# A change to a kernel

A Trainium2 kernel in raw Bass. Each change is traced through the code before it is run; then its result is given, and at the end why.

## The inputs

From the reference program:

~~~python
kernel_name = 'mk_conv_seq_d4_conv_nhwc768_r4_a6371a'
~~~

The reference program's inputs, by name, type and shape:

~~~text
x: float32 [4, 16, 16, 192]
L0_conv_norm1_g: float32 [192]
L0_conv_norm1_b: float32 [192]
L0_conv_qkv_w: float32 [192, 576]
L0_conv_qkv_b: float32 [576]
L0_conv_proj_w: float32 [192, 192]
L0_conv_proj_b: float32 [192]
L0_conv_rel_pos_h: float32 [27, 16]
L0_conv_rel_pos_w: float32 [27, 16]
L0_conv_norm2_g: float32 [192]
L0_conv_norm2_b: float32 [192]
L0_conv_mlp_w1: float32 [192, 768]
L0_conv_mlp_b1: float32 [768]
L0_conv_mlp_w2: float32 [768, 192]
L0_conv_mlp_b2: float32 [192]
L1_conv_wq: float32 [192, 576]
L1_conv_bq: float32 [576]
L1_conv_wk: float32 [192, 576]
L1_conv_bk: float32 [576]
L1_conv_wv: float32 [192, 576]
L1_conv_bv: float32 [576]
L1_conv_rel_pos_0: float32 [31, 48]
L1_conv_rel_pos_1: float32 [31, 48]
L1_conv_wo: float32 [576, 192]
L1_conv_bo: float32 [192]
L1_conv_ln1_scale: float32 [192]
L1_conv_ln1_offset: float32 [192]
L1_conv_ln2_scale: float32 [192]
L1_conv_ln2_offset: float32 [192]
L1_conv_w1: float32 [192, 768]
L1_conv_b1: float32 [768]
L1_conv_w2: float32 [768, 192]
L1_conv_b2: float32 [192]
L2_conv_g1: float32 [192]
L2_conv_beta1: float32 [192]
L2_conv_w_qkv: float32 [192, 576]
L2_conv_b_qkv: float32 [576]
L2_conv_w_proj: float32 [192, 192]
L2_conv_b_proj: float32 [192]
L2_conv_rel_pos_h: float32 [27, 16]
L2_conv_rel_pos_w: float32 [27, 16]
L2_conv_g2: float32 [192]
L2_conv_beta2: float32 [192]
L2_conv_w_fc1: float32 [192, 768]
L2_conv_b_fc1: float32 [768]
L2_conv_w_fc2: float32 [768, 192]
L2_conv_b_fc2: float32 [192]
L3_conv_w1: float32 [2, 8, 24, 24]
L3_conv_b1: float32 [2, 8, 24]
L3_conv_w2: float32 [2, 8, 24, 24]
L3_conv_b2: float32 [2, 8, 24]
~~~

## The kernel

This version passes the check below. Parts that the changes do not touch are left out, as marked.

~~~python
from contextlib import ExitStack
import numpy as np
import concourse.bass as bass
from concourse import mybir
F32 = mybir.dt.float32
F32R = mybir.dt.float32r
ALU = mybir.AluOpType
ACT = mybir.ActivationFunctionType
AX = mybir.AxisListType
NB, IMG, C = 4, 16, 192
TOK = IMG * IMG
NT = NB * TOK
TILES = NT // 128
CK = C // 2
HEADS, HALF = 12, 6
FF = 4 * C
FM = FF // 128
BIG = 2.0 ** 100
EDGE = 14
INNER = EDGE * EDGE
HALF_IN = INNER // 2
RIGHT = IMG * (IMG - EDGE)
BORDER = IMG * IMG - INNER
EDGES = 2 * BORDER
FIRST_EDGE = NB * INNER
PAD_KEYS = INNER - (IMG - EDGE) ** 2
FIRST_PAD = FIRST_EDGE + EDGES
PROBS = 2 * FIRST_EDGE + 2 * EDGES + 4 * EDGES
WINDOWS = 6
FREQ = IMG // 2 + 1
MODES = IMG * FREQ
MT = MODES // 2
NBLK, BS = 8, C // 8
SHRINK = 0.01
class Layer:
    def __init__(self, index, head_dim, window, eps, gelu):
        self.index, self.hd, self.win, self.eps, self.gelu = index, head_dim, window, eps, gelu
        self.pads = IMG % window != 0
        self.dim = HEADS * head_dim
        self.scale = head_dim ** -0.5
        self.per_chunk = CK // head_dim
        self.chunks = HEADS // self.per_chunk
        self.slot = 32 if head_dim == 16 else 64
        self.vcol = 32 if head_dim == 16 else 49
        self.per_group = 128 // self.slot
        self.groups = HEADS // self.per_group
        self.rel = 2 * window - 1
# ... lines 48 to 51 left out
        self.tiles = 1 if head_dim == 16 else 2
        self.ring = 6 if head_dim == 16 else 4
        parts = 2 if self.tiles == 1 else 1
        self.rel_row = 3 * head_dim if self.tiles == 1 else head_dim
        self.mask_row = self.rel_row + 2 * parts * window
        self.max_row = self.mask_row + (WINDOWS + 2 if self.pads else 0)
        self.rows = self.max_row + 2
        self.depth = (self.rows,) if self.tiles == 1 else (2 * head_dim + 2 * window, self.rows)
        self.aug_dmas = 3 if self.tiles == 1 else 6
        self.score_banks, self.unit_banks = ((2, 3, 4), (5,)) if self.tiles == 1 else ((2, 3), (4, 5))
        self.units = 6 if self.pads else 4
        self.pv_steps = 5 if self.pads else 4
        self.max_units = 6 if self.pads else 4
        self.max_rows = 120 if self.pads else 128
        self.max_cols = 20 if self.pads else 16
        self.max_dmas = 2 if self.pads else 1
        self.per_pair = 4 if self.tiles == 1 else 8
LAYERS = [Layer(0, 16, 14, 1e-5, ACT.Gelu), Layer(1, 48, 16, 1e-5, ACT.Gelu_apprx_tanh),
          Layer(2, 16, 14, 1e-6, ACT.Gelu)]
def border():
    right = [(y, x, 0 if y < EDGE else 2) for y in range(IMG) for x in range(EDGE, IMG)]
    return right + [(y, x, 1) for y in range(EDGE, IMG) for x in range(EDGE)]
def key_constants(L):
    w, parts = L.win, 2 if L.tiles == 1 else 1
    n = L.keys if L.pads else TOK
    hot = np.zeros((w, parts, 2, n), np.float32)
    masks = np.zeros((WINDOWS + 2 if L.pads else 0, n), np.float32)
    ones = np.ones((2, n), np.float32)
    def place(j, kh, kw):
        hot[w - 1 - kh, :, 0, j] = 1
        hot[w - 1 - kw, :, 1, j] = 1
# ... lines 83 to 107 left out
def query_masks():
    m = np.zeros((WINDOWS + 2, NT), np.float32)
    for b in range(NB):
        for i, (_, _, window) in enumerate(border()):
            j = edge_queries(b // 2).start + b % 2 * BORDER + i
            m[:WINDOWS, j] = -BIG
            m[b % 2 * 3 + window, j] = 0
            m[WINDOWS, j] = -BIG if window == 0 else 0
            m[WINDOWS + 1, j] = -BIG if window == 1 else 0
    return m
def edge_queries(k):
    return slice(FIRST_EDGE + k * EDGES, FIRST_EDGE + (k + 1) * EDGES)
def edge_keys(k):
    at = FIRST_EDGE + k * (EDGES + PAD_KEYS)
    return slice(at, at + EDGES)
def inner_keys(b, part=None):
    if part is None:
        return slice(b * INNER, (b + 1) * INNER)
    return slice(b * INNER + part * HALF_IN, b * INNER + (part + 1) * HALF_IN)
def pad_keys_of(pc):
    half = PAD_KEYS // 2
    return slice(FIRST_PAD + pc * half, FIRST_PAD + (pc + 1) * half)
def fourier():
    pos = np.arange(IMG)
    h, w, kh, kw = np.meshgrid(pos, pos, pos, np.arange(FREQ), indexing="ij")
    ang = 2 * np.pi * ((h * kh + w * kw) % IMG) / IMG
    cos, sin = np.cos(ang).reshape(TOK, MODES) / IMG, np.sin(ang).reshape(TOK, MODES) / IMG
    weight = np.tile(np.where((np.arange(FREQ) == 0) | (np.arange(FREQ) == FREQ - 1), 1.0, 2.0), IMG)
    fwd = np.concatenate([cos, -sin], 1)
    inv = np.stack([(cos * weight).T, (-sin * weight).T])
    fwd = fwd.reshape(2, 128, 2 * MODES).transpose(1, 0, 2)
    inv = inv.reshape(2, 2, MT, TOK).transpose(2, 1, 0, 3)
    return np.ascontiguousarray(fwd, np.float32), np.ascontiguousarray(inv, np.float32)
class Count:
    def __init__(self, nc, ctx, name, per_layer, step=1):
        self.sem = ctx.enter_context(nc.semaphore(name))
        self.base = [sum(per_layer[:i]) for i in range(len(per_layer) + 1)]
        self.step = step
    def at(self, layer, i):
        return self.sem, self.step * (self.base[layer] + i + 1)
SLOTS = max(L.ring for L in LAYERS)
MAX_BANK, TR_BANK, O_BANK = (0, 1), 5, (6, 7)
def alternate(main, extra):
    taken = 0
    for i, step in enumerate(main):
        yield step, False
        while taken * len(main) < (i + 1) * len(extra):
            yield extra[taken], True
            taken += 1
def spread(main, extra):
    return [step for step, _ in alternate(main, extra)] if main else extra
def chunk_units(c):
    return [(kind, c, u) for kind in ("q", "k", "rh", "rw") for u in range(2)]
def first_chunk(L, heads):
    early = [("q", 0, 0)] if L.pads else [("q", 0, 0), ("k", 0, 0)]
    out = [(*unit, 4 + k) for k, unit in enumerate(early)]
    out.append(("turn", 0, 1, 2))
    out += [(*unit, k % 4) for k, unit in enumerate(u for u in chunk_units(0) if u not in early)]
    out += [("aug", h, 0, 0) for h in range(heads)]
    return out + [("v", t, 0, 4 + 2 * (t % 2)) for t in range(L.vtiles)]
def windowed_attention(L):
    out = first_chunk(L, L.ring)
    units = chunk_units(1)
    ahead = 3
    for h in range(ahead):
        out += [(*unit, 2 + k % 2) for k, unit in enumerate(units[2 * h:2 * h + (2 if h < 2 else 4)])]
        out += [("max", h, k, 0) for k in range(L.max_units)]
        if h:
            out.append(("maxT", h - 1, 0, 0))
    late = []
    for h in range(HEADS):
        beside = {k: [] for k in range(L.units)}
        if h + ahead - 1 < HEADS:
            beside[1].append(("maxT", h + ahead - 1, 0, 0))
        for k, step in late:
            beside[k].append(step)
        late = []
        if h >= 2:
            pair = h // 2 * 2 - 2
            values = [("pv", pair, k, 0) for k in range(L.pv_steps)]
            for k, step in zip((1, 3, 5), values[:3]) if h % 2 == 0 else zip((1, 3), values[3:]):
                beside[k].append(step)
            if h % 2 and (pair + 2) % L.per_group == 0:
                g = pair // L.per_group
                beside[4] += [("copy_o", g, 0, 0), ("sums", g, 0, 0)]
                late = [(3, ("inverse", g, 0, 0)), (5, ("divide", g, 0, 0))]
        for k in range(L.units):
            out.append(("scores", h, k, 0))
            if k == L.units - 1 and h + L.ring < HEADS:
                out.append(("aug", h + L.ring, 0, 0))
            if h + ahead < HEADS:
                out.append(("max", h + ahead, k, 0))
            out += beside[k]
    out += [step for _, step in late]
    g = L.groups - 1
    out += [("pv", HEADS - 2, k, 0) for k in range(L.pv_steps)]
    return out + [("copy_o", g, 0, 0), ("sums", g, 0, 0), ("inverse", g, 0, 0), ("divide", g, 0, 0)]
def whole_attention(L):
    out = []
    upfront = L.tiles
    out += first_chunk(L, L.per_chunk)
    units = [unit for c in range(1, L.chunks) for unit in chunk_units(c)]
    beside = [(*unit, 2 + k % 2) for k, unit in enumerate(units[:4 * L.tiles])]
    units = units[4 * L.tiles:]
    out += beside[:2 * L.tiles]
    out += [("max", 0, k, 0) for k in range(4)] + [("max", 1, 0, 0), ("maxT", 0, 0, 0)]
    out += [("max", 1, k, 0) for k in range(1, 4)] + [beside[2 * L.tiles], ("maxT", 1, 0, 0)]
    out += beside[2 * L.tiles + 1:]
    if L.tiles == 2:
        out += [("aug", h, 0, 0) for h in range(L.per_chunk, 2 * L.per_chunk)]
    waiting = list(range(upfront * L.per_chunk, HEADS))
    ready, scored = upfront * L.per_chunk, 0
    def lay_out_heads():
        while waiting and waiting[0] < ready and waiting[0] - L.ring < scored:
            out.append(("aug", waiting.pop(0), 0, 0))
    finished = []
    for h in range(0, HEADS, 2):
        main = [("scores", a, k, 0) for a in (h, h + 1) for k in range(L.units)]
        main += [("pv", h, k, 0) for k in range(NB)]
        maxima = []
        if h + 2 < HEADS:
            maxima = [("max", a, k, 0) for a in (h + 2, h + 3) for k in range(4)] + [("maxT", h + 3, 0, 0)]
            maxima.insert(5, ("maxT", h + 2, 0, 0))
        mine, units = units[:L.per_pair], units[L.per_pair:]
        extra = [(*unit, L.unit_banks[k % len(L.unit_banks)]) for k, unit in enumerate(mine)]
        first = L.tiles - 1 if h else 4
        fill = extra[:first] + spread(maxima[:6], extra[first:]) + maxima[6:]
        for k, part in enumerate(finished):
            fill.insert(min(1 + 3 * k, len(fill)), part)
        for step, filled in alternate(main, fill):
            if not filled:
                out.append(step)
                if step[0] == "scores" and step[2] == L.units - 1:
                    scored = step[1] + 1
                    lay_out_heads()
            else:
                out.append(step)
                if step[0] == "rw" and step[2] == 1:
                    ready = (step[1] + 1) * L.per_chunk
                    lay_out_heads()
        if (h + 2) % L.per_group == 0:
            g = h // L.per_group
            out.append(("copy_o", g, 0, 0))
            out.append(("sums", g, 0, 0))
            finished = [("inverse", g, 0, 0), ("divide", g, 0, 0)]
        else:
            finished = []
    out += finished
    assert not units and not waiting
    return out
def attention_steps(L):
    n = L.index
    out = []
    if n == 0:
# ... lines 262 to 277 left out
def all_steps():
    for L in LAYERS:
        for step, i, u, bank in attention_steps(L):
            if step in ("next_ln", "next_turn"):
                yield LAYERS[L.index + 1], step[5:], i, u, bank
            else:
                yield L, step, i, u, bank
def build(nc, io, out):
    with ExitStack() as ctx:
        _build(nc, ctx, io, out)
def _build(nc, ctx, io, out):
    def sb(where, name, shape, dt=F32):
        return where.enter_context(nc.sbuf_tensor(name, shape, dt))
    def count(name, per_layer, step=1):
        return Count(nc, ctx, name, per_layer, step)
    X = sb(ctx, "X", [128, TILES, C])
    XNOS = sb(ctx, "XNOS", [128, TILES * C])
    XN = XNOS[:, :].rearrange("p (t c) -> p t c", t=TILES)
    OS = XNOS[:, 0:NT].rearrange("p (k t) -> p k t", k=2)
    XT = sb(ctx, "XT", [CK, 2, NT])
    IDN = sb(ctx, "IDN", [128, 128])
    STAT = sb(ctx, "STAT", [128, TILES, 6])
    MV = sb(ctx, "MV", [128, TILES, 2])
    STD = sb(ctx, "STD", [128, TILES])
    RSTD = sb(ctx, "RSTD", [128, TILES])
    EPS = sb(ctx, "EPS", [128, 2])
    WQKV = sb(ctx, "WQKV", [CK, 2, 3 * max(L.dim for L in LAYERS)])
    COL = [sb(ctx, f"COL{L.index}", [128, 8 + 2 * L.chunks + FM]) for L in LAYERS]
    SKB = [sb(ctx, f"SKB{L.index}", [CK, L.chunks]) for L in LAYERS]
    VB = [sb(ctx, f"VB{L.index}", [128, L.dim]) for L in LAYERS]
    B2 = [sb(ctx, f"B2_{L.index}", [128, C]) for L in LAYERS]
    RB = [sb(ctx, f"RB{L.index}", [CK, 2, L.rel, L.per_chunk]) for L in LAYERS]
    PS = ctx.enter_context(nc.psum_tensor("PS", [128, 8, 512], F32))
    mem = []
    for L in LAYERS:
# ... lines 313 to 317 left out
        rw = L.per_chunk * L.win
# ... lines 319 to 348 left out
    spectral.enter_context(nc.sbuf_tensor("under_mlp", [128, 11000], F32))
    FW = sb(spectral, "FW", [128, 2, 2 * MODES])
    GI = sb(spectral, "GI", [MT, 2, 2, TOK])
    WS = sb(spectral, "WS", [CK, 2, 2, 2, CK])
# ... lines 353 to 356 left out
    XF = sb(spectral, "XF", [CK, 2, 2, NB * MODES])
    O1 = sb(spectral, "O1", [CK, 2, 2, NB * MODES])
    O2 = sb(spectral, "O2", [MT, 2, NB, 2, 2, CK])
    SH = sb(spectral, "SH", [MT, 2, 2, 2 * C])
    Y = sb(spectral, "Y", [128, TILES, C])
    spectral.close()
    def per(f):
        return [f(L) for L in LAYERS] + [0]
    dve_step = ctx.enter_context(nc.semaphore("dve_step"))
# ... lines 366 to 392 left out
    rh_hi_done, rw_hi_done = count("rh_hi_done", two), count("rw_hi_done", two)
    one = per(lambda L: L.chunks)
    q_hi, q_lo, k_hi, k_lo = (count(x, one) for x in ("q_hi", "q_lo", "k_hi", "k_lo"))
    aug_in = [count(f"aug_in{r}", per(lambda L: L.aug_dmas * len(range(r, HEADS, L.ring)) * (r < L.ring)), 16)
              for r in range(SLOTS)]
    max_psum = count("max_psum", per(lambda L: HEADS * L.max_units))
    max_done = count("max_done", per(lambda L: HEADS * L.max_units))
    max_hi, max_lo = count("max_hi", [HEADS] * 3 + [0]), count("max_lo", [HEADS] * 3 + [0])
    maxT_psum = count("maxT_psum", [HEADS] * 3 + [0])
    maxT_done = count("maxT_done", [HEADS] * 3 + [0])
    max_row_in = [count(f"max_row_in{p}", per(lambda L: HALF * L.max_dmas), 16)
                  for p in (0, 1)]
    scores_psum = count("scores_psum", per(lambda L: HEADS * L.units))
    probs_done = count("probs_done", per(lambda L: HEADS * L.units))
    pv_done = count("pv_done", per(lambda L: HEADS // 2 * L.pv_steps))
    o_copied = count("o_copied", per(lambda L: 2 * L.groups))
    one_group = per(lambda L: L.groups)
    sums_in, inv_stored, inv_in = (count(x, one_group, 16) for x in ("sums_in", "inv_stored", "inv_in"))
    sums_inv = count("sums_inv", one_group)
    o_done = count("o_done", per(lambda L: 2 * L.groups))
    proj_psum = count("proj_psum", [TILES] * 3 + [0])
    x_mid = count("x_mid", [TILES] * 3 + [0])
# ... lines 415 to 428 left out
    def aug_at(L, h):
        return aug_in[h % L.ring].at(L.index, (h // L.ring + 1) * L.aug_dmas - 1)
    def max_row_at(L, h):
        return max_row_in[h % 2].at(L.index, (h // 2 + 1) * L.max_dmas - 1)
    def chunk_read(L, c):
        return [aug_at(L, h) for h in range(c * L.per_chunk, (c + 1) * L.per_chunk)]
    def inverses(L, g):
        return io["inverses"][g * L.per_group:(g + 1) * L.per_group, :]
    def values(L, t, h):
        return mem[L.index]["V"][0:v_rows(L, t), t, h * L.vcol:h * L.vcol + L.slot]
    def image(ap):
        return ap.rearrange("r (b y x) -> r b y x", b=NB, y=IMG)
    def by_window(ap, b=NB):
        first = b * INNER
        edges = ap[:, first:first + b * BORDER].rearrange("r (b e) -> r b e", b=b)
        return (ap[:, 0:first].rearrange("r (b y x) -> r b y x", b=b, y=EDGE),
                edges[:, :, 0:RIGHT].rearrange("r b (y x) -> r b y x", y=IMG),
                edges[:, :, RIGHT:].rearrange("r b (y x) -> r b y x", x=EDGE))
    def by_place(ap):
        return ap[:, :, 0:EDGE, 0:EDGE], ap[:, :, :, EDGE:], ap[:, :, EDGE:, 0:EDGE]
# ... lines 449 to 468 left out
    def v_rows(L, t):
        return 128 if not L.pads else HALF_IN if t < 2 * NB else EDGES
    def raw(ap):
        return ap.bitcast(F32) if ap.dtype == F32R else ap
    block = ctx.enter_context(nc.Block())
    @block.sync
    def _(sp):
# ... lines 476 to 480 left out
        def load_wqkv(n):
            sp.dma_start(WQKV[:, :, 0:3 * LAYERS[n].dim], io[f"wqkv{n}"]).then_inc(wqkv_in.sem, 16)
        def load_constants(L):
            n, m = L.index, mem[L.index]
# ... lines 485 to 499 left out
        def load_proj(n):
            sp.dma_start(mem[n]["WP"][:, :, :], io[f"wp{n}"]).then_inc(wp_in.sem, 16)
        load_wqkv(0)
        for L in LAYERS:
            n = L.index
            for dst, src in ((RB[n][:, :, :, :], io[f"rb{n}"]), (VB[n][:, :], io[f"vb{n}"].partition_broadcast(128)),
                             (B2[n][:, :], io[f"b2_{n}"].partition_broadcast(128)),
                             (COL[n][:, :], io[f"col{n}"]))[:3 if n == 0 else 4]:
# ... lines 508 to 510 left out
        for L, step, h, u, bank in all_steps():
            n, m = L.index, mem[L.index]
            if step == "aug":
                s, c, i = h % L.ring, h // L.per_chunk, h % L.per_chunk
                if h >= L.ring:
                    sp.wait_ge(*scores_psum.at(n, L.units * (h - L.ring + 1) - 1))
                hd, end = L.hd, L.tiles - 1
                mine = slice(i * hd, (i + 1) * hd)
                sp.wait_ge(*q_lo.at(n, c))
                if L.pads:
                    moves = [(m["QA"][0:3 * hd, 0, s, :], m["QHL"][mine, :, :])]
                else:
                    moves = [(m["QA"][0:2 * hd, 0, s, :], m["QHL"][mine, :, :]),
                             (m["QA"][0:hd, end, s, :], m["QHL"][mine, 0, :])]
                for dst, src in moves:
                    sp.dma_start(raw(dst), raw(src)).then_inc(aug_in[s].sem, 16)
                sp.wait_ge(*k_lo.at(n, c))
                if L.pads:
                    moves = [(m["KA"][0:3 * hd, 0, s, :], m["KHL"][mine, :, :])]
                else:
                    twice = m["KHL"][mine, 0, :].unsqueeze(1).broadcast_to([hd, 2, L.keys])
                    moves = [(m["KA"][0:2 * hd, 0, s, :], twice), (m["KA"][0:hd, end, s, :], m["KHL"][mine, 1, :])]
                for dst, src in moves:
                    sp.dma_start(raw(dst), raw(src)).then_inc(aug_in[s].sem, 16)
# ... lines 535 to 539 left out
                else:
                    moves = [(m["QA"][2 * hd:2 * hd + 2 * L.win, 0, s, :], m["REL"][i::L.per_chunk, 0, :]),
                             (m["QA"][L.rel_row:L.mask_row, 1, s, :], m["REL"][i::L.per_chunk, 1, :])]
                for dst, src in moves:
                    sp.dma_start(raw(dst), raw(src)).then_inc(aug_in[s].sem, 16)
            elif step == "maxT":
                s, p = h % L.ring, h % 2
                row = m["QA"][L.max_row:L.rows, L.tiles - 1, s, :]
                sp.wait_ge(*maxT_done.at(n, h))
                if L.pads:
                    moves = [(row[:, 0:FIRST_EDGE], m["NR"][0:4 * NB, p, 0:HALF_IN]),
                             (row[:, FIRST_EDGE:], m["NR"][4 * NB:, p, :])]
                else:
                    moves = [(row, m["NR"][:, p, :])]
                for dst, src in moves:
                    sp.dma_start(raw(dst), raw(src)).then_inc(max_row_in[p].sem, 16)
            elif step == "scores" and h == HEADS - 3 and u == 0:
                for wait in chunk_read(L, L.chunks - 1):
                    sp.wait_ge(*wait)
                sp.dma_start(m["W1"][:, :, :], io[f"w1_{n}"]).then_inc(mlp_in.sem, 16)
                sp.dma_start(m["W2"][:, :, :], io[f"w2_{n}"]).then_inc(mlp_in.sem, 16)
            elif step == "sums":
                sp.wait_ge(*o_copied.at(n, 2 * h + 1))
                if h:
                    sp.wait_ge(*sums_inv.at(n, h - 1))
                sp.dma_start(m["SUMS"][:, 0, :], OS[L.hd::L.slot, :, :]).then_inc(sums_in.sem, 16)
            elif step == "inverse":
                sp.wait_ge(*sums_inv.at(n, h))
                sp.dma_start(inverses(L, h).rearrange("g (p c) -> (g p) c", p=L.slot), m["SUMS"][:, 1, :])\
                    .then_inc(inv_stored.sem, 16)
            elif step == "divide":
                if h == 0 and L.pads:
                    sp.wait_ge(*k_lo.at(n, L.chunks - 1))
                sp.wait_ge(*inv_stored.at(n, h))
                sp.dma_start(m["OT"][:, h, :], inverses(L, h).unsqueeze(1).broadcast_to([L.per_group, L.slot, NT]))\
                    .then_inc(inv_in.sem, 16)
            elif step == "proj" and h == 0 and u == 0:
                if n + 1 < len(LAYERS):
                    sp.wait_ge(*rw_done.at(n, 2 * L.chunks - 1))
                    load_wqkv(n + 1)
            elif step == "ln" and h == 1 and u == 1:
# ... lines 581 to 598 left out
    def _(pool):
        def prepare(L):
            n, m = L.index, mem[L.index]
            if n:
                pool.wait_ge(*x_mid.at(n - 1, TILES - 1))
            nc.gpsimd.memset(m["HL"][:, :, :].bitcast(F32), 0.0).then_inc(hl_zero.sem, 1)
            v = m["V"][:, :, 0:HEADS * L.vcol].rearrange("p t (h d) -> p t h d", h=HEADS)
            for t in range(L.vtiles):
                if L.vcol > L.hd + 1:
                    nc.gpsimd.memset(v[:, t, :, L.hd + 1:], 0.0)
                if L.slot > L.vcol:
                    nc.gpsimd.memset(m["V"][:, t, HEADS * L.vcol:], 0.0)
                ins = nc.gpsimd.memset(v[:, t, :, L.hd:L.hd + 1], 1.0)
            ins.then_inc(v_ones.sem, 1)
            if L.pads:
                pool.wait_ge(*const_in.at(0, 10))
                nc.gpsimd.memset(m["BV"][:, :, L.hd + 1:], 0.0)
                nc.gpsimd.memset(m["BV"][:, :, L.hd:L.hd + 1], 1.0)
                nc.gpsimd.tensor_copy(m["BV"][:, :, 0:L.hd],
                                      VB[n][0:L.pc, :].rearrange("p (h d) -> p h d", h=HEADS))\
                    .then_inc(pad_values.sem, 1)
        prepare(LAYERS[0])
        for L, step, i, u, bank in all_steps():
            n, m = L.index, mem[L.index]
            if step == "k" and u == 1 or step == "q" and u == 1 and not L.pads:
                part, done, hi_done, lo_done = (m["QHL"], q_done, q_hi, q_lo) if step == "q" else \
                    (m["KHL"], k_done, k_hi, k_lo)
                if i:
                    for wait in chunk_read(L, i - 1):
                        pool.wait_ge(*wait)
                pool.wait_ge(*done.at(n, 2 * i + 1))
# ... lines 630 to 655 left out
        pool.wait_ge(*spectral_in.at(3, 4))
        nc.gpsimd.tensor_scalar(W1N[:, :, :], WS[:, 0, :, 1, :], -1.0, None, ALU.mult).then_inc(w_prep.sem, 1)
        nc.gpsimd.tensor_copy(W2S[:, :, 0, :, :], WS[:, 1, :, :, :])
        nc.gpsimd.tensor_copy(W2S[:, :, 1, 1, :], WS[:, 1, :, 0, :]).then_inc(w_prep.sem, 1)
        nc.gpsimd.tensor_scalar(W2S[:, :, 1, 0, :], WS[:, 1, :, 1, :], -1.0, None, ALU.mult).then_inc(w_prep.sem, 1)
        for u in range(8):
            pool.wait_ge(*s2_biased.at(3, u))
# ... lines 663 to 667 left out
    def _(act):
        act.wait_ge(*first_in.at(0, 2))
        for L, step, i, u, bank in all_steps():
            n, m = L.index, mem[L.index]
            if step == "ln":
                s, tiles = i, slice(4 * u, 4 * u + 4)
                e = 1 if L.eps == 1e-6 else 0
                act.wait_ge(*mean_var.at(n, 2 * s + u))
                nc.scalar.activation(STD[:, tiles], MV[:, tiles, 1], ACT.Sqrt, bias=EPS[:, e:e + 1])\
                    .then_inc(std_done.sem, 1)
            elif step == "turn":
                s = i
                g = COL[n][0:CK, 4 * s:4 * s + 4]
                for k in range(2):
                    act.wait_ge(*xt_psum.at(n, 4 * s + 2 * u + k))
                    nc.scalar.activation(XT[:, k, u * 512:(u + 1) * 512], PS[0:CK, bank + k, :], ACT.Identity,
                                         scale=g[:, k:k + 1], bias=g[:, 2 + k:3 + k]).then_inc(xt_done.sem, 1)
            elif step in ("q", "k"):
                if i and u == 0:
                    act.wait_ge(*psum_of["rw"].at(n, 2 * (i - 1) + 1))
                    act.wait_ge(*(q_lo if step == "q" else k_lo).at(n, i - 1))
                act.wait_ge(*psum_of[step].at(n, 2 * i + u))
                dst = m[step][:, u * 512:(u + 1) * 512]
                if step == "q":
                    nc.scalar.activation(dst, PS[0:CK, bank, :], ACT.Identity, bias=COL[n][0:CK, 8 + i:9 + i])\
                        .then_inc(q_done.sem, 1)
                else:
                    if i == 0 and u == 0:
                        act.wait_ge(*skb_done.at(n, 0))
                    pieces = [(dst, PS[0:CK, bank, :])]
                    if L.pads and u == 1:
# ... lines 699 to 704 left out
            elif step in ("rh", "rw"):
                act.wait_ge(*psum_of[step].at(n, 2 * i + u))
                if i and u == 0:
                    for wait in chunk_read(L, i - 1):
                        act.wait_ge(*wait)
                for dst, src in rel_views(L, m, step, u, bank, 0):
                    ins = nc.scalar.activation(dst, src, ACT.Copy)
                ins.then_inc((rh_hi_done if step == "rh" else rw_hi_done).sem, 1)
            elif step == "scores":
                h, k = i, u
                j = L.units * h + k
                bank = L.score_banks[j % len(L.score_banks)]
                if L.pads:
                    if h >= 4:
                        act.wait_ge(*pv_done.at(n, L.pv_steps * (h // 2 - 2) + min(k, 4)))
                    size, at, wide = ((HALF_IN, 2 * k * INNER, 2 * INNER) if k < 4 else
                                      (EDGES, 2 * FIRST_EDGE, 2 * EDGES) if k == 4 else
                                      (L.pc, 2 * FIRST_EDGE + 2 * EDGES, 4 * EDGES))
                    dst, src = m["PT"][0:size, h % 4, at:at + wide], PS[0:size, bank, 0:wide]
                else:
                    if h >= 2:
                        act.wait_ge(*pv_done.at(n, L.pv_steps * (h // 2 - 1) + 2 * (k // 2) + 1))
                    dst, src = m["PT"][:, h % 2, k % 2, (k // 2) * 512:(k // 2 + 1) * 512], PS[:, bank, :]
                act.wait_ge(*scores_psum.at(n, j))
                nc.scalar.activation(dst, src, ACT.Exp).then_inc(probs_done.sem, 1)
            elif step == "copy_o":
                act.wait_ge(*pv_done.at(n, (i + 1) * L.per_group // 2 * L.pv_steps - 1))
                if i:
                    act.wait_ge(*o_done.at(n, 2 * i - 1))
                elif L.pads:
                    act.wait_ge(*q_lo.at(n, L.chunks - 1))
                for k in range(2):
                    pieces = [(OS[:, k, :], PS[:, O_BANK[k], :])]
                    if L.pads:
                        pieces = zip(by_place(OS[:, k, :].rearrange("p (b y x) -> p b y x", b=2, y=IMG)),
                                     by_window(PS[:, O_BANK[k], :], 2))
                    for dst, src in pieces:
                        ins = nc.scalar.activation(dst, src, ACT.Copy)
                    ins.then_inc(o_copied.sem, 1)
            elif step == "gelu":
                j = FM * u + i
                act.wait_ge(*up_psum.at(n, j))
                b1 = 8 + 2 * L.chunks + i
                nc.scalar.activation(m["HT"][:, i, u * 512:(u + 1) * 512], PS[:, bank, :], L.gelu,
                                     bias=COL[n][:, b1:b1 + 1]).then_inc(gelu_done.sem, 1)
        act.wait_ge(*spectral_in.at(3, 4))
        for u in range(0, 8, 2):
            b, cc = divmod(u, 2)
            act.wait_ge(*fwd_psum.at(3, u))
            nc.scalar.activation(XF[:, cc, :, b * MODES:(b + 1) * MODES],
                                 PS[0:CK, u, 0:2 * MODES].rearrange("p (r m) -> p r m", r=2), ACT.Copy)\
                .then_inc(fwd_done.sem, 1)
        for u in range(8):
            cc, r, half = u // 4, u // 2 % 2, u % 2
            act.wait_ge(*s1_psum.at(3, u))
            nc.scalar.activation(O1[:, cc, r, half * 2 * MODES:(half + 1) * 2 * MODES], PS[0:CK, u, 0:2 * MODES],
                                 ACT.Relu, bias=SB1[:, cc, r:r + 1]).then_inc(s1_done.sem, 1)
    @block.vector
    def _(dve):
        steps = [0]
        def link(ins):
            steps[0] += 1
            ins.then_inc(dve_step, 1)
            dve.wait_ge(dve_step, steps[0])
        dve.wait_ge(*first_in.at(0, 2))
        for L, step, i, u, bank in all_steps():
# ... lines 771 to 796 left out
            elif step == "v":
# ... lines 798 to 801 left out
                dve.wait_ge(*v_psum.at(n, t))
                nh, rows = HEADS if L.hd == 16 else HEADS // 2, v_rows(L, t)
                v = m["V"][0:rows, t, 0:HEADS * L.vcol].rearrange("p (h d) -> p h d", h=HEADS)
                for g in range(HEADS // nh):
                    ins = nc.vector.tensor_tensor(
                        v[:, g * nh:(g + 1) * nh, 0:L.hd],
                        PS[0:rows, bank + g, 0:nh * L.hd].rearrange("p (h d) -> p h d", h=nh),
                        VB[n][0:rows, g * nh * L.hd:(g + 1) * nh * L.hd].rearrange("p (h d) -> p h d", h=nh), ALU.add)
                ins.then_inc(v_done.sem, 1)
            elif step == "q" and i == 0 and u == 0:
                if n:
                    dve.wait_ge(*const_in.at(0, 10))
                nc.vector.tensor_scalar(SKB[n][:, :], COL[n][0:CK, 8 + L.chunks:8 + 2 * L.chunks], L.scale,
                                        None, ALU.mult).then_inc(skb_done.sem, 1)
            elif step == "q" and u == 1 and L.pads:
                if i:
                    for wait in chunk_read(L, i - 1):
                        dve.wait_ge(*wait)
                dve.wait_ge(*q_done.at(n, 2 * i + 1))
                src = by_place(image(m["q"]))
                hi, lo = by_window(m["QHL"][:, 0, :]), by_window(m["QHL"][:, 1, :])
# ... lines 823 to 830 left out
            elif step == "k" and u == 0 and L.pads:
                if i:
                    dve.wait_ge(*k_lo.at(n, i - 1))
                nc.vector.tensor_scalar(m["k"][:, FIRST_PAD:FIRST_PAD + PAD_KEYS],
                                        COL[n][0:CK, 8 + L.chunks + i:9 + L.chunks + i].broadcast_to([CK, PAD_KEYS]),
                                        L.scale, None, ALU.mult).then_inc(pad_keys.sem, 1)
            elif step in ("rh", "rw"):
                hi_done, done = (rh_hi_done, rh_done) if step == "rh" else (rw_hi_done, rw_done)
# ... lines 839 to 842 left out
            elif step == "max":
# ... lines 844 to 851 left out
                else:
                    dst, src = nm[0:EDGES, 4 + u:5 + u], PS[0:EDGES, bank, 0:EDGES + PAD_KEYS]
                nc.vector.tensor_reduce(dst, src, AX.X, ALU.max, negate=True).then_inc(max_done.sem, 1)
                if u == L.max_units - 1:
                    if h == 0:
# ... lines 857 to 897 left out
        def shrink(u):
            b, mt = divmod(u, 2)
            dve.wait_ge(*s2_clamped.at(3, u))
            view = "p (c r k) -> p r c k"
            nc.vector.tensor_tensor(O2[:, mt, b, :, :, :], SH[:, 0, u % 2, :].rearrange(view, c=2, r=2),
                                    SH[:, 1, u % 2, :].rearrange(view, c=2, r=2), ALU.subtract)\
                .then_inc(s2_done.sem, 1)
# ... lines 905 to 918 left out
    def _(pe):
        free_by = {}
        def claim(bank, event):
            if bank in free_by:
                pe.wait_ge(*free_by[bank])
            free_by[bank] = event
        def mm(dst, lhsT, rhs, start, stop, loose=False):
            return nc.tensor.matmul(dst, lhsT, rhs, start=start, stop=stop, skip_group_check=loose)
        pe.wait_ge(*first_in.at(0, 2))
        for L, step, i, u, bank in all_steps():
# ... lines 929 to 1011 left out
            elif step == "scores":
# ... lines 1013 to 1031 left out
                elif k == NB:
                    for e in range(2):
                        last = mm(PS[0:EDGES, bank, e * EDGES:(e + 1) * EDGES],
                                  m["KA"][0:L.rows, 0, s, edge_keys(e)],
                                  m["QA"][0:L.rows, 0, s, edge_queries(e)], True, True)
                else:
                    for pc in range(2):
                        last = mm(PS[0:L.pc, bank, pc * 2 * EDGES:(pc + 1) * 2 * EDGES],
                                  m["KA"][0:L.rows, 0, s, pad_keys_of(pc)],
                                  m["QA"][0:L.rows, 0, s, FIRST_EDGE:NT], True, True)
                last.then_inc(scores_psum.sem, 1)
            elif step == "pv":
                pair = (i, i + 1)
                if i % L.per_group == 0 and u == 0:
                    for k in range(2):
                        claim(O_BANK[k], o_copied.at(n, 2 * (i // L.per_group) + k))
                if i == 0 and u == 0:
                    pe.wait_ge(*v_done.at(n, L.vtiles - 1))
                o = {(h, k): PS[h % L.per_group * L.slot:(h % L.per_group + 1) * L.slot, O_BANK[k], :]
                     for h in pair for k in range(2)}
                if not L.pads:
                    b = u
                    pe.wait_ge(*probs_done.at(n, L.units * (i + 1) + 2 * (u // 2) + 1))
                    for kc in range(2):
                        for h in pair:
                            last = mm(o[h, b // 2][:, (b % 2) * TOK:(b % 2 + 1) * TOK], values(L, 2 * b + kc, h),
                                      m["PT"][:, h % 2, kc, b * TOK:(b + 1) * TOK],
                                      b % 2 == 0 and kc == 0, kc == 1, True)
                elif u < NB:
                    b = u
                    pe.wait_ge(*probs_done.at(n, L.units * (i + 1) + u))
                    for kc in range(2):
                        at = (2 * b + kc) * INNER
                        for h in pair:
                            last = mm(o[h, b // 2][:, (b % 2) * INNER:(b % 2 + 1) * INNER], values(L, 2 * b + kc, h),
                                      m["PT"][0:HALF_IN, h % 4, at:at + INNER],
                                      b % 2 == 0 and kc == 0, kc == 1, True)
                else:
                    pe.wait_ge(*probs_done.at(n, L.units * (i + 1) + L.units - 1))
                    if i == 0:
                        pe.wait_ge(*pad_values.at(n, 0))
                    for e in range(2):
                        at = 2 * FIRST_EDGE + e * EDGES
                        for h in pair:
                            mm(o[h, e][:, 2 * INNER:], values(L, 2 * NB + e, h),
                               m["PT"][0:EDGES, h % 4, at:at + EDGES], False, False, True)
                        for pc in range(2):
                            at = 2 * FIRST_EDGE + 2 * EDGES + (2 * pc + e) * EDGES
                            for h in pair:
                                last = mm(o[h, e][:, 2 * INNER:], m["BV"][:, h, :],
                                          m["PT"][0:L.pc, h % 4, at:at + EDGES], False, pc == 1, True)
                last.then_inc(pv_done.sem, 1)
            elif step == "proj":
                t = i
# ... lines 1086 to 1150 left out
def _pack(inputs):
    def f(name):
        return np.asarray(inputs[name])
    def cols(v, parts):
        return v.reshape(-1, parts).T
    def rows(w, parts):
        return w.reshape(-1, parts, w.shape[-1]).transpose(1, 0, 2)
    names = [("L0_conv_", "norm1_g norm1_b norm2_g norm2_b rel_pos_h rel_pos_w proj_w proj_b "
                          "mlp_w1 mlp_b1 mlp_w2 mlp_b2"),
             ("L1_conv_", "ln1_scale ln1_offset ln2_scale ln2_offset rel_pos_0 rel_pos_1 wo bo w1 b1 w2 b2"),
             ("L2_conv_", "g1 beta1 g2 beta2 rel_pos_h rel_pos_w w_proj b_proj w_fc1 b_fc1 w_fc2 b_fc2")]
    arrays = {"x": f("x").reshape(NT, C)}
    for L, (prefix, keys) in zip(LAYERS, names):
        n = L.index
        g1, o1, g2, o2, rh, rw, wp, bp, w1, b1, w2, b2 = (f(prefix + k) for k in keys.split())
        if n == 1:
            wqkv = np.concatenate([f(prefix + k) for k in ("wq", "wk", "wv")], 1)
            bqkv = np.concatenate([f(prefix + k) for k in ("bq", "bk", "bv")])
        else:
            wqkv, bqkv = (f(prefix + k) for k in (("qkv_w", "qkv_b") if n == 0 else ("w_qkv", "b_qkv")))
        col = np.zeros((128, 8 + 2 * L.chunks + FM), np.float32)
        at = 0
        for v, parts in ((g1, CK), (o1, CK), (g2, CK), (o2, CK), (bqkv[:2 * L.dim], CK), (b1, 128)):
            c = cols(v, parts)
            col[:parts, at:at + c.shape[1]] = c
            at += c.shape[1]
        place = np.zeros((L.per_group, L.slot, L.groups, C), np.float32)
        place[:, :L.hd] = wp.reshape(L.groups, L.per_group, L.hd, C).transpose(1, 2, 0, 3)
        place[0, L.hd, 0] = bp
        rb = np.zeros((L.per_chunk, L.hd, 2, L.rel, L.per_chunk), np.float32)
        for i in range(L.per_chunk):
            rb[i, :, 0, :, i] = rh.T
            rb[i, :, 1, :, i] = rw.T
        arrays |= {f"col{n}": col, f"wqkv{n}": rows(wqkv, CK), f"wp{n}": place.reshape(128, L.groups, C),
                   f"rb{n}": rb.reshape(CK, 2, L.rel, L.per_chunk), f"w1_{n}": rows(w1, CK),
                   f"w2_{n}": rows(w2, 128), f"vb{n}": bqkv[2 * L.dim:], f"b2_{n}": b2,
                   f"kc{n}": key_constants(L)}
    arrays["qm"] = query_masks()
    arrays["idn"] = np.eye(128, dtype=np.float32)
    arrays["eps"] = np.tile(np.array([1e-5, 1e-6], np.float32), (128, 1))
    arrays["fwd"], arrays["inv"] = fourier()
    per = CK // BS
    ws = np.zeros((per, BS, 2, 2, 2, per, BS), np.float32)
    for layer, name in enumerate(("w1", "w2")):
        w = f("L3_conv_" + name).reshape(2, 2, per, BS, BS)
        for i in range(per):
            ws[i, :, layer, :, :, i] = w[:, :, i].transpose(2, 1, 0, 3)
    arrays["ws"] = ws.reshape(CK, 2, 2, 2, CK)
# ... lines 1199 to 1201 left out
def kernel(**inputs):
    import concourse.bacc as _bacc
    from concourse.bass_utils import run_bass_kernel_spmd as _run
    nc = _bacc.Bacc("TRN2", target_bir_lowering=False, num_devices=1)
    arrays = _pack(inputs)
    io = {k: nc.dram_tensor(f"in_{k}", v.shape, F32, kind="ExternalInput").ap() for k, v in arrays.items()}
    io["inverses"] = nc.dram_tensor("inverses", (HEADS, NT), F32).ap()
    out = nc.dram_tensor("out_y", (NT, C), F32, kind="ExternalOutput").ap()
    build(nc, io, out)
    r = _run(nc, [{f"in_{k}": v for k, v in arrays.items()}], core_ids=[0])
    return r.results[0]["out_y"].reshape(NB, IMG, IMG, C)
~~~

## The check

Each version is built for the chip and then run in the instruction-level simulator with its race detector on. The run must end, and the outputs must be finite and agree with the reference within bounds. A version can fail by a data race, a semaphore race, a deadlock, NaN or inf, wrong values, a read of memory that it has not written, or a refusal by the build. The simulator fills memory that was never written with NaN and refuses most reads of bytes that still belong to an earlier tile. The race detector takes semaphore waits and drains, with what follows from them, as order. Queue order serves between TensorE's matmuls and transposes, except in the row-tile case below; on another engine it does not order a compute instruction's write after an earlier compute instruction's read, whatever the distance. It also counts as data races, when nothing orders them, two engines on one PSUM bank and 32-partition quadrant, reads included; two matmuls from different row tiles of one tiling mode into one bank and quadrant; and two Pool instructions in which different Q7 cores both read or both write the same 16 partitions, the cores being counted from each operand's start partition. A wait on an engine's compute instruction covers its earlier compute instructions. Most reads of SBUF or PSUM bytes last written under another tensor's name are refused, padding included.

## Change 1, to the kernel above

~~~diff
--- before.py
+++ after.py
@@ -60,6 +60,7 @@
         self.aug_dmas = 3 if self.tiles == 1 else 6
         self.score_banks, self.unit_banks = ((2, 3, 4), (5,)) if self.tiles == 1 else ((2, 3), (4, 5))
         self.units = 6 if self.pads else 4
+        self.pv_heads = 4 if self.pads else 2
         self.pv_steps = 5 if self.pads else 4
         self.max_units = 6 if self.pads else 4
         self.max_rows = 120 if self.pads else 128
@@ -162,45 +163,61 @@
     early = [("q", 0, 0)] if L.pads else [("q", 0, 0), ("k", 0, 0)]
     out = [(*unit, 4 + k) for k, unit in enumerate(early)]
     out.append(("turn", 0, 1, 2))
-    out += [(*unit, k % 4) for k, unit in enumerate(u for u in chunk_units(0) if u not in early)]
+    for k, unit in enumerate(u for u in chunk_units(0) if u not in early):
+        out.append((*unit, k % 4))
+        if L.pads and unit == ("q", 0, 1):
+            out.append(("split", 0, 0, 0))
     out += [("aug", h, 0, 0) for h in range(heads)]
     return out + [("v", t, 0, 4 + 2 * (t % 2)) for t in range(L.vtiles)]
 def windowed_attention(L):
     out = first_chunk(L, L.ring)
-    units = chunk_units(1)
-    ahead = 3
-    for h in range(ahead):
-        out += [(*unit, 2 + k % 2) for k, unit in enumerate(units[2 * h:2 * h + (2 if h < 2 else 4)])]
-        out += [("max", h, k, 0) for k in range(L.max_units)]
-        if h:
-            out.append(("maxT", h - 1, 0, 0))
-    late = []
+    later = chunk_units(1)
+    out += [(*unit, 2 + k % 2) for k, unit in enumerate(later[:4])]
+    ahead = 2
+    out += [("max", 0, k, 0) for k in range(L.max_units)]
+    out += [("max", 1, k, 0) for k in range(2)] + [("maxT", 0, 0, 0)]
+    out += [("max", 1, k, 0) for k in range(2, L.max_units)]
+    main, late = [], []
     for h in range(HEADS):
-        beside = {k: [] for k in range(L.units)}
-        if h + ahead - 1 < HEADS:
-            beside[1].append(("maxT", h + ahead - 1, 0, 0))
-        for k, step in late:
-            beside[k].append(step)
+        first = h - L.pv_heads
+        values = [("pv", first, k, 0) for k in range(L.pv_steps)] if h and h % L.pv_heads == 0 else []
+        for k in range(L.units):
+            main.append((("scores", h, k, 0), 2 * INNER if k < NB else 2 * EDGES if k == NB else 4 * EDGES))
+            if h == 0 and k in (3, 5) or h == 1 and k in (1, 3):
+                if (h, k) == (0, 3):
+                    main.append((("split", 1, 0, 0), 0))
+                main.append(((*later[4 + 2 * h + k // 4 if h == 0 else 6 + k // 2], TR_BANK), 1024))
+            if h == 2 and k == 0:
+                main += [(("aug", m, 0, 0), 0) for m in (L.ring, L.ring + 1)]
+            if h >= 2 and k == L.units - 1 and h + L.ring < HEADS:
+                main.append((("aug", h + L.ring, 0, 0), 0))
+            if k < len(values):
+                main.append((values[k], 8 * INNER if k < NB else 24 * EDGES))
+            main += [(step, 0) for at, step in late if at == k]
         late = []
-        if h >= 2:
-            pair = h // 2 * 2 - 2
-            values = [("pv", pair, k, 0) for k in range(L.pv_steps)]
-            for k, step in zip((1, 3, 5), values[:3]) if h % 2 == 0 else zip((1, 3), values[3:]):
-                beside[k].append(step)
-            if h % 2 and (pair + 2) % L.per_group == 0:
-                g = pair // L.per_group
-                beside[4] += [("copy_o", g, 0, 0), ("sums", g, 0, 0)]
-                late = [(3, ("inverse", g, 0, 0)), (5, ("divide", g, 0, 0))]
-        for k in range(L.units):
-            out.append(("scores", h, k, 0))
-            if k == L.units - 1 and h + L.ring < HEADS:
-                out.append(("aug", h + L.ring, 0, 0))
-            if h + ahead < HEADS:
-                out.append(("max", h + ahead, k, 0))
-            out += beside[k]
-    out += [step for _, step in late]
+        if values and h % L.per_group == 0:
+            g = h // L.per_group - 1
+            main += [(("copy_o", g, 0, 0), 0), (("sums", g, 0, 0), 0)]
+            late = [(3, ("inverse", g, 0, 0)), (5, ("divide", g, 0, 0))]
+    maxima = [("max", m, k, 0) for m in range(ahead, HEADS) for k in range(L.max_units)]
+    end = sum(wide for step, wide in main[:main.index((("scores", HEADS - 2, 0, 0), 2 * INNER))])
+    spent, taken, turned = 0, 0, 1
+    for step, wide in main:
+        out.append(step)
+        spent += wide
+        while taken < len(maxima) and taken * end < spent * len(maxima):
+            out.append(maxima[taken])
+            taken += 1
+            if turned < ahead + (taken - 2) // L.max_units:
+                out.append(("maxT", turned, 0, 0))
+                turned += 1
+        if taken == len(maxima) and turned < HEADS and step[0] == "scores":
+            out.append(("maxT", turned, 0, 0))
+            turned += 1
+        if step == ("scores", HEADS - 2, 1, 0):
+            out.append(("weights", 0, 0, 0))
     g = L.groups - 1
-    out += [("pv", HEADS - 2, k, 0) for k in range(L.pv_steps)]
+    out += [("pv", HEADS - L.pv_heads, k, 0) for k in range(L.pv_steps)]
     return out + [("copy_o", g, 0, 0), ("sums", g, 0, 0), ("inverse", g, 0, 0), ("divide", g, 0, 0)]
 def whole_attention(L):
     out = []
@@ -252,6 +269,8 @@
             finished = [("inverse", g, 0, 0), ("divide", g, 0, 0)]
         else:
             finished = []
+        if h == HEADS - 2:
+            out.append(("weights", 0, 0, 0))
     out += finished
     assert not units and not waiting
     return out
@@ -404,7 +423,7 @@
                   for p in (0, 1)]
     scores_psum = count("scores_psum", per(lambda L: HEADS * L.units))
     probs_done = count("probs_done", per(lambda L: HEADS * L.units))
-    pv_done = count("pv_done", per(lambda L: HEADS // 2 * L.pv_steps))
+    pv_done = count("pv_done", per(lambda L: HEADS // L.pv_heads * L.pv_steps))
     o_copied = count("o_copied", per(lambda L: 2 * L.groups))
     one_group = per(lambda L: L.groups)
     sums_in, inv_stored, inv_in = (count(x, one_group, 16) for x in ("sums_in", "inv_stored", "inv_in"))
@@ -515,7 +534,7 @@
                 if h >= L.ring:
                     sp.wait_ge(*scores_psum.at(n, L.units * (h - L.ring + 1) - 1))
                 hd, end = L.hd, L.tiles - 1
-                mine = slice(i * hd, (i + 1) * hd)
+                mine = slice(i, None, L.per_chunk)
                 sp.wait_ge(*q_lo.at(n, c))
                 if L.pads:
                     moves = [(m["QA"][0:3 * hd, 0, s, :], m["QHL"][mine, :, :])]
@@ -553,7 +572,7 @@
                     moves = [(row, m["NR"][:, p, :])]
                 for dst, src in moves:
                     sp.dma_start(raw(dst), raw(src)).then_inc(max_row_in[p].sem, 16)
-            elif step == "scores" and h == HEADS - 3 and u == 0:
+            elif step == "weights":
                 for wait in chunk_read(L, L.chunks - 1):
                     sp.wait_ge(*wait)
                 sp.dma_start(m["W1"][:, :, :], io[f"w1_{n}"]).then_inc(mlp_in.sem, 16)
@@ -620,7 +639,7 @@
         prepare(LAYERS[0])
         for L, step, i, u, bank in all_steps():
             n, m = L.index, mem[L.index]
-            if step == "k" and u == 1 or step == "q" and u == 1 and not L.pads:
+            if step in ("q", "k") and u == 1 and not (L.pads and step == "q"):
                 part, done, hi_done, lo_done = (m["QHL"], q_done, q_hi, q_lo) if step == "q" else \
                     (m["KHL"], k_done, k_hi, k_lo)
                 if i:
@@ -716,7 +735,7 @@
                 bank = L.score_banks[j % len(L.score_banks)]
                 if L.pads:
                     if h >= 4:
-                        act.wait_ge(*pv_done.at(n, L.pv_steps * (h // 2 - 2) + min(k, 4)))
+                        act.wait_ge(*pv_done.at(n, L.pv_steps * ((h - 4) // L.pv_heads) + min(k, 4)))
                     size, at, wide = ((HALF_IN, 2 * k * INNER, 2 * INNER) if k < 4 else
                                       (EDGES, 2 * FIRST_EDGE, 2 * EDGES) if k == 4 else
                                       (L.pc, 2 * FIRST_EDGE + 2 * EDGES, 4 * EDGES))
@@ -728,7 +747,7 @@
                 act.wait_ge(*scores_psum.at(n, j))
                 nc.scalar.activation(dst, src, ACT.Exp).then_inc(probs_done.sem, 1)
             elif step == "copy_o":
-                act.wait_ge(*pv_done.at(n, (i + 1) * L.per_group // 2 * L.pv_steps - 1))
+                act.wait_ge(*pv_done.at(n, (i + 1) * L.per_group // L.pv_heads * L.pv_steps - 1))
                 if i:
                     act.wait_ge(*o_done.at(n, 2 * i - 1))
                 elif L.pads:
@@ -813,7 +832,7 @@
                     dve.wait_ge(*const_in.at(0, 10))
                 nc.vector.tensor_scalar(SKB[n][:, :], COL[n][0:CK, 8 + L.chunks:8 + 2 * L.chunks], L.scale,
                                         None, ALU.mult).then_inc(skb_done.sem, 1)
-            elif step == "q" and u == 1 and L.pads:
+            elif step == "split":
                 if i:
                     for wait in chunk_read(L, i - 1):
                         dve.wait_ge(*wait)
@@ -1041,7 +1060,7 @@
                                   m["QA"][0:L.rows, 0, s, FIRST_EDGE:NT], True, True)
                 last.then_inc(scores_psum.sem, 1)
             elif step == "pv":
-                pair = (i, i + 1)
+                pair = range(i, i + L.pv_heads)
                 if i % L.per_group == 0 and u == 0:
                     for k in range(2):
                         claim(O_BANK[k], o_copied.at(n, 2 * (i // L.per_group) + k))
@@ -1051,7 +1070,7 @@
                      for h in pair for k in range(2)}
                 if not L.pads:
                     b = u
-                    pe.wait_ge(*probs_done.at(n, L.units * (i + 1) + 2 * (u // 2) + 1))
+                    pe.wait_ge(*probs_done.at(n, L.units * pair[-1] + 2 * (u // 2) + 1))
                     for kc in range(2):
                         for h in pair:
                             last = mm(o[h, b // 2][:, (b % 2) * TOK:(b % 2 + 1) * TOK], values(L, 2 * b + kc, h),
@@ -1059,7 +1078,7 @@
                                       b % 2 == 0 and kc == 0, kc == 1, True)
                 elif u < NB:
                     b = u
-                    pe.wait_ge(*probs_done.at(n, L.units * (i + 1) + u))
+                    pe.wait_ge(*probs_done.at(n, L.units * pair[-1] + u))
                     for kc in range(2):
                         at = (2 * b + kc) * INNER
                         for h in pair:
@@ -1067,7 +1086,7 @@
                                       m["PT"][0:HALF_IN, h % 4, at:at + INNER],
                                       b % 2 == 0 and kc == 0, kc == 1, True)
                 else:
-                    pe.wait_ge(*probs_done.at(n, L.units * (i + 1) + L.units - 1))
+                    pe.wait_ge(*probs_done.at(n, L.units * pair[-1] + L.units - 1))
                     if i == 0:
                         pe.wait_ge(*pad_values.at(n, 0))
                     for e in range(2):
@@ -1168,6 +1187,9 @@
             bqkv = np.concatenate([f(prefix + k) for k in ("bq", "bk", "bv")])
         else:
             wqkv, bqkv = (f(prefix + k) for k in (("qkv_w", "qkv_b") if n == 0 else ("w_qkv", "b_qkv")))
+        order = np.arange(2 * L.dim).reshape(2 * L.chunks, L.per_chunk, L.hd).transpose(0, 2, 1).ravel()
+        order = np.concatenate([order, np.arange(2 * L.dim, 3 * L.dim)])
+        wqkv, bqkv = wqkv[:, order], bqkv[order]
         col = np.zeros((128, 8 + 2 * L.chunks + FM), np.float32)
         at = 0
         for v, parts in ((g1, CK), (o1, CK), (g2, CK), (o2, CK), (bqkv[:2 * L.dim], CK), (b1, 128)):
@@ -1177,10 +1199,10 @@
         place = np.zeros((L.per_group, L.slot, L.groups, C), np.float32)
         place[:, :L.hd] = wp.reshape(L.groups, L.per_group, L.hd, C).transpose(1, 2, 0, 3)
         place[0, L.hd, 0] = bp
-        rb = np.zeros((L.per_chunk, L.hd, 2, L.rel, L.per_chunk), np.float32)
+        rb = np.zeros((L.hd, L.per_chunk, 2, L.rel, L.per_chunk), np.float32)
         for i in range(L.per_chunk):
-            rb[i, :, 0, :, i] = rh.T
-            rb[i, :, 1, :, i] = rw.T
+            rb[:, i, 0, :, i] = rh.T
+            rb[:, i, 1, :, i] = rw.T
         arrays |= {f"col{n}": col, f"wqkv{n}": rows(wqkv, CK), f"wp{n}": place.reshape(128, L.groups, C),
                    f"rb{n}": rb.reshape(CK, 2, L.rel, L.per_chunk), f"w1_{n}": rows(w1, CK),
                    f"w2_{n}": rows(w2, 128), f"vb{n}": bqkv[2 * L.dim:], f"b2_{n}": b2,
~~~

### Trace

1. The hunks in order.
   - `pv_heads` is 4 for windowed layers and 2 for the other.
   - `first_chunk` emits a new `("split", 0, 0, 0)`.
   - `windowed_attention` is rewritten: `ahead` goes from 3 to 2, later units use `TR_BANK` (5), pv covers four heads, and maxima and `maxT` are paced by `spent` against `end`.
   - A `weights` step replaces the W1/W2 trigger.
   - `pv_done` counts and waits are divided by `pv_heads`.
   - The aug `mine` slice becomes strided; `_pack` reorders q/k columns and RB rows to match.
   - The pool condition is respelled; the DVE q split moves to the `split` step.
   - PE pv takes `pair = range(i, i + L.pv_heads)` and waits on `pair[-1]`.

2. pv counts. Are producer and waiter indices consistent? Windowed: groups i=0,4,8 give 3*5=15 increments, equal to `HEADS // L.pv_heads * L.pv_steps`. The exp for h=4, k=0 waits on index `5*((4-4)//4)+0` = 0, which is pv(0,0); for h=8 it is 5, pv(4,0); for h=11, k=5 it is 9. PT slot `h % 4` is reused only after the pv that reads that region. `copy_o` i=0 waits on index 4, and i=2 on 14. The other layer has pv_heads 2 and per_group 2, so its numbers stay as before. This closes.

3. PSUM in pv. Four heads of slot 32 write four quadrants of banks 6 and 7. `start` is `b % 2 == 0 and kc == 0`, once per bank and quadrant. The Trainium skill's PSUM page says `first_mm` clears one bank over the quadrants written, so heads do not clear each other, and the edge columns from `2 * INNER` on are overwritten first and then accumulated. Sound.

4. Head layout. Is the stride consistent? `order` maps each chunk from (head, d) to (d, head), so head i owns rows i, i+6, ..., which `slice(i, None, L.per_chunk)` reads as 16 rows. RB is rebuilt as (hd, per_chunk). `bqkv` is reordered along with its weights, and v columns stay. No mismatch among the printed lines.

5. `split` and aug. split(0) follows q(0,1), its former place. split(1) lies at h=0, k=3 and waits on augs 0..5, all emitted in `first_chunk`. Later units: h=0 gives `later[4]`, `later[5]`; h=1 gives `later[6]`, `later[7]`. Augs 6 and 7 come at h=2, k=0 and wait for scores of heads 0 and 1, which are earlier on the PE. Augs 8..11 follow heads 2..5. No cycle here.

6. Pacing of maxima and `maxT`, by hand. INNER=196, EDGES=120. Scores widths per head: 4*392 + 240 + 480 = 2288. Later units add 4*1024 = 4096 over heads 0 and 1. A pv group adds 4*1568 + 2880 = 9152, in heads 4 and 8. `end` is the sum before scores(10,0): 22880 + 4096 + 18304 = 45280. There are 10*6 = 60 maxima, so maximum number i is emitted once `spent` exceeds i*754.67.

7. When does each `maxT` come, against `scores` of the same head on the PE? The rule is `turned < ahead + (taken - 2) // L.max_units`, starting from `turned` = 1.
   - maxT(1): taken=2, i.e. i=1, spent > 754.7; reached at scores(0,1) with 784. Before scores(1,0).
   - maxT(2): taken=8, i=7, spent > 5282.7; reached in head 1 (4336 to 8672). Before scores(2,0).
   - maxT(3): taken=14, i=13, spent > 9810.7; reached in head 2 (8672 to 10960). Before scores(3,0).
   - maxT(4): taken=20, i=19, spent > 14338.7. All of head 3 ends at 4*2288 + 4096 = 13248.

8. Head 4 in exact integers. At spent=13248 the right side is 794880; 17*45280 = 769760 is below it and 18*45280 = 815040 is above. So taken=18 and `turned` stays at 4 since 2 + 16//6 = 4. Next in `main` is scores(4,0): it is appended first, spent=13640, right side 818400. Number 18 goes out (815040), taken=19, 2 + 17//6 = 4, so no maxT. Number 19 needs 860320. Then pv(0,0) is appended, spent=15208, right side 912480, number 19 goes out, taken=20, 2 + 18//6 = 5, and maxT(4) is finally appended. Emitted order: scores(4,0), max(5,0), pv(0,0), max(5,1), maxT(4).

9. Does scores(4,0) need maxT(4)? The exp is `nc.scalar.activation(dst, src, ACT.Exp)` with no bias, so the subtracted maximum must enter through QA rows `max_row:rows`. The SP `maxT` step writes those rows, its first move being `row[:, 0:FIRST_EDGE]`, the inner queries that units 0..3 use. It waits on `maxT_done.at(n, 4)`, which follows the transpose that PE issues at step maxT(4). The printed scores matmuls read `m["QA"][0:L.rows, ...]`. The PE wait on `max_row_at` and the k<NB matmuls are in lines 1013 to 1031, left out; `max_row_at` exists for such a wait, and the passing schedule always emitted maxT(h) before scores(h,0).

10. Can the wait be met by other increments? `max_row_at(L, 4)` is `max_row_in[0]` index (2+1)*2-1 = 5, value 96 in layer 0: two DMAs each for heads 0, 2 and 4. Without head 4 it stands at 64. PE waits at scores(4,0), and its own queue holds maxT(4) behind it. The TensorE page lets only weight loads be pulled ahead; matmuls keep program order. So PE never reaches the transpose, DVE and SP never get head 4's row, and nothing releases PE.

11. Later heads: maxT(5) needs i=25, spent > 18866.7, inside head 4 (ends at 24688), before scores(5,0). The reversal is at head 4 alone. `weights` sits at scores(10,1), after all augs; harmless.

12. Weighing. Counts, layouts and PSUM flags hold. The reversed order of scores(4,0) and maxT(4) is fixed at build time and holds on every schedule. With a wait on the max row the PE waits on itself; only if no such wait existed would it be a read of QA rows not yet written instead. The forecast is a deadlock in the first layer at head 4.

Verdict before the run: it deadlocks (chance of passing: 4 in 100).

### Result

The version deadlocked.

~~~text
DeadlockException: Deadlock detected!
simulate(): machine quiescent with 19 timeline(s) still parked — deadlock:
  core 0 I-1061: parked on SemWait { wait: SyncWait { sync_type: semaphore, id: 154, ant_name: Some("pv_done"), wait_mode: sem_ge_imm, wait_value: Some(1), wait_reg: None }, receive_overhead_ns: 4 }
  core 0 I-172: parked on SemWait { wait: SyncWait { sync_type: semaphore, id: 149, ant_name: Some("maxT_done"), wait_mode: sem_ge_imm, wait_value: Some(5), wait_reg: None }, receive_overhead_ns: 0 }
  core 0 I-2182: parked on SemWait { wait: SyncWait { sync_type: semaphore, id: 144, ant_name: Some("max_psum"), wait_mode: sem_ge_imm, wait_value: Some(31), wait_reg: None }, receive_overhead_ns: 7 }
  core 0 I-3736: parked on SemWait { wait: SyncWait { sync_type: semaphore, id: 150, ant_name: Some("max_row_in0"), wait_mode: sem_ge_imm, wait_value: Some(96), wait_reg: None }, receive_overhead_ns: 12 }
  core 0 I-698: parked on SemWait { wait: SyncWait { sync_type: semaphore, id: 158, ant_name: Some("inv_in"), wait_mode: sem_ge_imm, wait_value: Some(16), wait_reg: None }, receive_overhead_ns: 35 }
[cut]
~~~

## Trying a fix

Steps 8 and 10 found it: `max_row_in0` 96 is PE's wait for head 4; `maxT_done` 5 is SP's. Step 11 missed head 8: `maxT(8)` needs `taken` 44, hence `spent` over 32450.7, against 31552 before `scores(8,0)`. The repair must force both turns before those scores.

~~~diff
--- before.py
+++ after.py
@@ -204,7 +204,6 @@
     spent, taken, turned = 0, 0, 1
     for step, wide in main:
-        out.append(step)
-        spent += wide
-        while taken < len(maxima) and taken * end < spent * len(maxima):
+        head = step[1] if step[0] == "scores" else 0
+        while taken < len(maxima) and (turned <= head or taken * end < spent * len(maxima)):
             out.append(maxima[taken])
             taken += 1
@@ -212,4 +211,6 @@
                 out.append(("maxT", turned, 0, 0))
                 turned += 1
+        out.append(step)
+        spent += wide
         if taken == len(maxima) and turned < HEADS and step[0] == "scores":
             out.append(("maxT", turned, 0, 0))
~~~

Before `scores(4,0)` the loop now adds `max(5,0)`, `max(5,1)` and `maxT(4)`; before `scores(8,0)` it adds `max(9,0)`, `max(9,1)` and `maxT(8)`. Other heads keep their pace. `maxT(11)` moves from behind `scores(9,3)` to behind `scores(9,4)`, still early enough. Augs precede all their maxima, and no count changes. The remaining risk is a race or a wrong value past head 4, in left-out lines that the deadlock hid. Chance of passing: 85 in 100.

The patched version passed the check.

The pass confirms that putting `maxT(4)` and `maxT(8)` before their scores removes the deadlock, and the check found no further fault behind it; the patched version was not run on a chip. The patch cures the order and adds no wait. `maxT(4)` and `maxT(8)` now stand directly before `scores(4,0)` and `scores(8,0)`, so PE has no step between the transpose and the wait for its row.

## Why change 1 failed

Rule (code): one engine's queue runs its waits in order, so a step must not wait on a result that needs a later step of that queue. Before the change, `("maxT", h + ahead - 1, 0, 0)` stood beside `scores` of head h with `ahead` 3, so each turn from head 2 on came two heads early, whatever the widths of the other steps; those of heads 0 and 1 came before all scores. The skill's page on hangs lists unsatisfiable semaphore waits as a cause, so a chip would hang too (not run).

The trace in hindsight. The forecast was right, by the real cause; steps 6 to 8 and 10 decided it. False: step 11, "The reversal is at head 4 alone." Head 8 is reversed as well: after head 7 `taken` is 42, scores(8,0) brings 43, and only pv(4,0) brings the 44 that maxT(8) needs. The patched version mends this too, since `turned <= head` holds the loop open at scores(8,0). Step 9 rested on left-out lines for the PE wait; the `max_row_in0` wait in the message settles that it exists.

To carry over. When a schedule paces side work by an accumulated cost, work out for each consumer on the same in-order queue whether its producer step was emitted earlier, especially where a large cost such as a pv group makes the pace lag behind the consumer.
